# A change to a kernel

A Trainium2 kernel in Tile for eight cores. Each change is traced through the code before it is run; then its result is given, and at the end why.

## The inputs

From the reference program:

~~~python
kernel_name = 'mk_xattn_ffn_d1_seqx_r4_768578'
~~~

The reference program's inputs, by name, type and shape, before any split over the cores:

~~~text
x: bfloat16 [4, 512, 256]
ctx_1024: bfloat16 [4, 512, 256]
L0_xattn_Wq: bfloat16 [256, 256]
L0_xattn_bq: bfloat16 [256]
L0_xattn_Wk: bfloat16 [256, 256]
L0_xattn_bk: bfloat16 [256]
L0_xattn_Wv: bfloat16 [256, 256]
L0_xattn_bv: bfloat16 [256]
L0_xattn_Wo: bfloat16 [256, 256]
L0_xattn_bo: bfloat16 [256]
L0_ffn_norm_w: bfloat16 [256]
L0_ffn_wq: bfloat16 [256, 2048]
L0_ffn_keys: bfloat16 [8, 64, 2, 128]
L0_ffn_expert_down: bfloat16 [4096, 256]
L0_ffn_expert_up: bfloat16 [4096, 256]
~~~

## The kernel

This version passes the check below.

~~~python
import concourse.bass as bass
import concourse.tile as tile
from concourse import mybir
from concourse.masks import make_identity
dt = mybir.dt
A = mybir.AluOpType
AF = mybir.ActivationFunctionType
F32, F32R, BF16, F16, I32 = dt.float32, dt.float32r, dt.bfloat16, dt.float16, dt.int32
AX = mybir.AxisListType
EPS = 1e-5
SHIFT = 4.0
REC_MIN, REC_MAX = 1.0 / 60000, 20.0
SPLIT = (32, 0, 16, 0, 32, 0, 32, 16)
R8 = ("core_a", "core_b", "hbm")
def input_shard_spec():
    return {
        "x": (("core_a", "core_b"), "hbm", None),
        "ctx_1024": (("core_a", "core_b"), None, None),
        "L0_ffn_wq": (None, R8),
        "L0_ffn_keys": (R8, None, None, None),
        "L0_ffn_expert_down": (R8, None),
    }
def kernel(tc, ins, outs):
    nc = tc.nc
    with tc.sbuf_pool(name="cst", bufs=1) as cst, tc.sbuf_pool(name="wk", bufs=2) as wk, tc.psum_pool(
        name="ps", bufs=1
    ) as pp:
        with tc.manual_schedule():
            unsafe = body(tc, ins, outs, cst, wk, pp, False)
        with tc.If(unsafe > 0):
            with tc.manual_schedule():
                body(tc, ins, outs, cst, wk, pp, True)
def body(tc, ins, outs, cst, wk, pp, safe):
    nc = tc.nc
    V, S, G, T = nc.vector, nc.scalar, nc.gpsimd, nc.tensor
    x_in = ins["x"][0]
    c_in = ins["ctx_1024"][0]
    GROUPS = [list(range(8))]
    def sb(name, shape, d=BF16, tag=None):
        return cst.tile(shape, d, name=name, **({"tag": tag} if tag else {}))
    def pbig(name="big"):
        return pp.tile([128, 1024], F32, name=name, tag="big", bufs=2)
    def pone(d=F32, n=512):
        return pp.tile([128, n], d, name="one", tag="one", bufs=3)
    def pacc(name):
        return pp.tile([128, 512], F32, name=name, tag="acc", bufs=1)
    xs = sb("xs", [128, 2, 256])
    cs = sb("cs", [128, 4, 256])
    w_k, w_q, w_v, w_o = (sb(n, [128, 2, 256]) for n in ("w_k", "w_q", "w_v", "w_o"))
    rows = sb("rows", [4, 256])
    borow = sb("borow", [1, 256])
    nwb = sb("nwb", [128, 256])
    wq2 = sb("wq2", [128, 2, 256])
    keys = sb("keys", [64, 256])
    dn = sb("dn", [128, 4, 256])
    up = sb("up", [128, 32, 256])
    def ld(eng, t, src):
        eng.dma_start(out=t, in_=src)
    def wsrc(n):
        return ins[n].rearrange("(k p) n -> p k n", p=128)
    ld(nc.sync, xs[:], x_in.rearrange("(n p) d -> p n d", p=128))
    ld(nc.scalar, w_q[:], wsrc("L0_xattn_Wq"))
    ld(nc.sync, cs[:], c_in.rearrange("(n p) d -> p n d", p=128))
    ld(nc.sync, w_k[:], wsrc("L0_xattn_Wk"))
    for i, n in enumerate(("L0_xattn_bq", "L0_xattn_bk", "L0_xattn_bv", "L0_ffn_norm_w")):
        ld(nc.sync, rows[i : i + 1, :], ins[n][:].unsqueeze(0))
    ld(nc.sync, w_v[:], wsrc("L0_xattn_Wv"))
    ld(nc.sync, keys[:], ins["L0_ffn_keys"].rearrange("h n p d -> (h n) (p d)"))
    ld(nc.sync, wq2[:], wsrc("L0_ffn_wq"))
    ld(nc.sync, w_o[:], wsrc("L0_xattn_Wo"))
    ld(nc.sync, borow[:], ins["L0_xattn_bo"][:].unsqueeze(0))
    ld(nc.sync, dn[:], ins["L0_ffn_expert_down"].rearrange("(a b) d -> b a d", b=128))
    ld(nc.sync, nwb[:], ins["L0_ffn_norm_w"][:].unsqueeze(0).broadcast_to([128, 256]))
    usrc = ins["L0_ffn_expert_up"].rearrange("(j p) d -> p j d", j=32)
    def load_up():
        for i in range(2):
            ld(nc.scalar, up[:, 16 * i : 16 * i + 16, :], usrc[:, 16 * i : 16 * i + 16, :])
    zer = sb("zer", [128, 512], BF16)
    V.memset(zer[:], 0.0)
    idb = sb("idb", [128, 128], BF16)
    make_identity(nc, idb[:])
    mhalf = sb("mhalf", [128, 2], F32)
    V.memset(mhalf[:], -0.5)
    nshift = sb("nshift", [128, 1], F32)
    V.memset(nshift[:], -SHIFT)
    m0 = sb("m0", [128, 8], F32)
    V.memset(m0[:], 1.0)
    avg = sb("avg", [128, 128], BF16)
    V.memset(avg[:], -1.0 / 256)
    idf = sb("idf", [128, 128], F32)
    make_identity(nc, idf[:])
    def warm(k):
        ps = pone()
        for _ in range(k):
            T.matmul(ps[:], zer[:, 0:128], zer[:], start=True, stop=True)
    warm(4)
    xmv = sb("xmv", [128, 2, 2], F32)
    xve = sb("xve", [128, 2], F32)
    xrs = sb("xrs", [128, 2], F32)
    xT = sb("xT", [128, 2, 256])
    xps = pone(BF16, 1024)
    for n in range(2):
        for k in range(2):
            T.transpose(xps[:, 256 * k + 128 * n : 256 * k + 128 * n + 128], xs[:, n, 128 * k : 128 * k + 128], idb[:])
    for n in range(2):
        st = wk.tile([128, 6], F32, name="st")
        V.bn_stats(st[:], xs[:, n, :])
        V.bn_aggr(xmv[:, n, :], st[:])
        if n == 0:
            V.tensor_copy(xT[:].rearrange("p k t -> p (k t)"), xps[:, 0:512])
    V.tensor_scalar(xve[:], xmv[:, :, 1], EPS, None, A.add)
    G.tensor_tensor(xrs[:], xve[:], mhalf[:], A.pow)
    msk = sb("msk", [128, 8], F32)
    G.affine_select(out=m0[:], in_=m0[:], pattern=[[-16, 8]], compare_op=A.is_ge, fill=0.0, base=0, channel_multiplier=1)
    G.affine_select(out=msk[:], in_=m0[:], pattern=[[16, 8]], compare_op=A.is_ge, fill=0.0, base=15, channel_multiplier=-1)
    vaug = sb("vaug", [128, 4, 16, 17], F16)
    G.memset(vaug[:], 1.0)
    qp = pbig("qp")
    qp1 = pacc("qp1")
    for dst, lhs in (
        (qp[:, 0:256], [avg[:], avg[:]]),
        (qp[:, 256:512], [xT[:, k, 0:128] for k in range(2)]),
        (qp1[:, 0:256], [xT[:, k, 128:256] for k in range(2)]),
    ):
        for k in range(2):
            T.matmul(dst, lhs[k], w_q[:, k, :], start=(k == 0), stop=(k == 1))
    cT = sb("cT", [128, 2, 512], tag="ev0")
    for k in range(2):
        ps = pone(BF16, 1024)
        for n in range(4):
            T.transpose(ps[:, 128 * n : 128 * n + 128], cs[:, n, 128 * k : 128 * k + 128], idb[:])
        S.copy(cT[:, k, :], ps[:, 0:512])
    bcol = sb("bcol", [128, 2, 4], F32)
    bps = pone(BF16, 1024)
    for g in range(2):
        T.transpose(bps[:, 4 * g : 4 * g + 4], rows[:, 128 * g : 128 * g + 128], idb[:4, :4])
    kT = sb("kT", [128, 2, 512], F32R, tag="ev1")
    qbd = sb("qbd", [128, 2, 2, 8, 128], F32R, tag="sh4")
    qT = sb("qT", [128, 2, 128], F32)
    xsum = sb("xsum", [128, 2], F32)
    wmean = sb("wmean", [128, 256], F32)
    qrow = wk.tile([128, 2, 256], F32, name="qrow", tag="gs", bufs=3)
    def kproj(g):
        ps = pone()
        for k in range(2):
            T.matmul(ps[:], w_k[:, k, 128 * g : 128 * g + 128], cT[:, k, :], start=(k == 0), stop=(k == 1))
        S.activation(kT[:, g, :], ps[:], AF.Identity, bias=bcol[:, g, 1:2])
    V.tensor_scalar(xsum[:], xmv[:, :, 0], 256.0, None, A.mult)
    V.tensor_copy(wmean[:], qp[:, 0:256])
    def qnorm(n):
        V.scalar_tensor_tensor(
            qrow[:, n, :], wmean[:], xsum[:, n : n + 1], qp1[:, 0:256] if n else qp[:, 256:512], A.mult, A.add
        )
        V.tensor_scalar(qrow[:, n, :], qrow[:, n, :], xrs[:, n : n + 1], None, A.mult)
        ps = pone()
        for g in range(2):
            T.transpose(ps[:, 128 * g : 128 * g + 128], qrow[:, n, 128 * g : 128 * g + 128], idf[:])
        return ps
    qt0 = qnorm(0)
    V.tensor_copy(bcol[:], bps[:, 0:8].rearrange("p (g f) -> p g f", g=2))
    kproj(0)
    kproj(1)
    for g in range(2):
        for hf in range(2):
            V.scalar_tensor_tensor(
                qbd[:, 0, g, 4 * hf : 4 * hf + 4],
                qt0[:, 128 * g : 128 * g + 128].unsqueeze(1).broadcast_to([128, 4, 128]),
                bcol[:, g, 0:1],
                msk[:, 4 * hf : 4 * hf + 4].unsqueeze(2).broadcast_to([128, 4, 128]),
                A.add,
                A.mult,
            )
    def qbd1():
        qt1 = qnorm(1)
        for g in range(2):
            V.tensor_scalar(qT[:, g, :], qt1[:, 128 * g : 128 * g + 128], bcol[:, g, 0:1], None, A.add)
            G.tensor_tensor(
                qbd[:, 1, g],
                qT[:, g, :].unsqueeze(1).broadcast_to([128, 8, 128]),
                msk[:].unsqueeze(2).broadcast_to([128, 8, 128]),
                A.mult,
            )
    iop = sb("iop", [128, 128, 4], BF16)
    iok = sb("iok", [128, 64], I32)
    Ps = {}
    ops = {}
    def block(b):
        if safe:
            return
        n, g, kb = b // 8, b // 4 % 2, b % 4
        if b % 4 == 0:
            Ps[n, g] = wk.tile([128, 4, 8, 128], F16, name="P", bufs=4)
        ps = pbig()
        for hf in range(2):
            T.matmul(
                ps[:, 512 * hf : 512 * hf + 512],
                kT[:, g, 128 * kb : 128 * kb + 128],
                qbd[:, n, g, 4 * hf : 4 * hf + 4, :],
                start=True,
                stop=True,
            )
        S.activation(Ps[n, g][:, kb].rearrange("p h t -> p (h t)"), ps[:], AF.Exp, bias=nshift[:], scale=0.25)
    def rowmax_attention(n):
        ops[n] = pacc("ops")
        buf = wk.tile([128, 4096], F16, name="P", tag="P", bufs=4)
        idh, pq, pt = buf[:, 0:128], buf[:, 512:1024], buf[:, 1024:1536]
        V.tensor_copy(idh, idb[:])
        mx = wk.tile([128, 1], F32, name="mx")
        for hh in range(16):
            g, h = hh // 8, hh % 8
            ps = pbig()
            T.matmul(ps[:, 0:512], qbd[:, n, g, h, :], kT[:, g, :], start=True, stop=True)
            V.tensor_reduce(mx[:], ps[:, 0:512], AX.X, A.max)
            V.tensor_scalar(mx[:], mx[:], -0.25, None, A.mult)
            S.activation(pq, ps[:, 0:512], AF.Exp, bias=mx[:], scale=0.25)
            tp = pp.tile([128, 2048], F16, name="big", tag="big", bufs=2)
            for kb in range(4):
                T.transpose(tp[:, 128 * kb : 128 * kb + 128], pq[:, 128 * kb : 128 * kb + 128], idh)
            V.tensor_copy(pt, tp[:, 0:512])
            for kb in range(4):
                T.matmul(
                    ops[n][:, 17 * hh : 17 * hh + 17], pt[:, 128 * kb : 128 * kb + 128], vaug[:, kb, hh, :], start=(kb == 0), stop=(kb == 3)
                )
    def pv(n, g, h0=0, h1=8):
        if safe:
            if g == 1:
                rowmax_attention(n)
            return
        if n not in ops:
            ops[n] = pacc("ops")
        for h in range(h0, h1):
            hh = 8 * g + h
            for kb in range(4):
                T.matmul(ops[n][:, 17 * hh : 17 * hh + 17], Ps[n, g][:, kb, h, :], vaug[:, kb, hh, :], start=(kb == 0), stop=(kb == 3))
    def values(n):
        ps = pone()
        for k in range(2):
            T.matmul(ps[:, 0:256], cT[:, k, 128 * n : 128 * n + 128], w_v[:, k, :], start=(k == 0), stop=(k == 1))
        V.tensor_copy(vaug[:, n, :, 0:16], ps[:, 0:256].rearrange("p (h d) -> p h d", h=16))
    wqT = sb("wqT", [128, 2, 2, 128])
    kyT = sb("kyT", [128, 2, 64])
    wpay = sb("wpay", [128, 2, 256])
    ew = sb("ew", [128, 8, 2, 2, 2, 64], tag="sh7")
    def fold1():
        ps = pone(BF16, 1024)
        for p in range(2):
            for k in range(2):
                i = 2 * p + k
                T.transpose(ps[:, 128 * i : 128 * i + 128], wq2[:, k, 128 * p : 128 * p + 128], idb[:])
            T.transpose(ps[:, 512 + 64 * p : 576 + 64 * p], keys[:, 128 * p : 128 * p + 128], idb[:64, :64])
        V.tensor_copy(kyT[:].rearrange("d p n -> d (p n)"), ps[:, 512:640])
        V.tensor_copy(wqT[:].rearrange("d p k e -> d (p k e)"), ps[:, 0:512])
    def fold2():
        ps = pone()
        for k in range(2):
            for p in range(2):
                i = 2 * k + p
                T.matmul(ps[:, 64 * i : 64 * i + 64], wqT[:, p, k, :], kyT[:, p, :], start=True, stop=True)
        for k in range(2):
            sl = slice(128 * k, 128 * k + 128)
            V.tensor_scalar(wpay[:, 0, sl], ps[:, sl], bcol[:, k, 3:4], None, A.mult)
            V.scalar_tensor_tensor(wpay[:, 1, sl], ps[:, sl], bcol[:, k, 3:4], wpay[:, 0, sl], A.mult, A.subtract)
        dst = ew[:].rearrange("q r a k p n -> q r (a k p n)")
        src = wpay[:].rearrange("q a f -> q (a f)")
        with tc.collective(replica_groups=GROUPS, shared_outs=[dst], sems=1) as cc:
            (recv,) = cc.sems
            cc.remote_dma_broadcast_einops(dst, src, remote_sem=recv, repeat="R p f -> S p R f")
            cc.wait_inc(recv, 16, acquire=[dst])
    dpay = sb("dpay", [128, 2, 4, 128])
    ed = sb("ed", [128, 8, 2, 4, 128])
    def down1():
        ps = pone(BF16, 1024)
        for k in range(2):
            for a in range(4):
                i = 4 * k + a
                T.transpose(ps[:, 128 * i : 128 * i + 128], dn[:, a, 128 * k : 128 * k + 128], idb[:])
        return ps
    def down2(ps):
        V.tensor_copy(dpay[:].rearrange("d k j p -> d (k j p)"), ps[:])
        dst = ed[:].rearrange("q r k j p -> q r (k j p)")
        src = dpay[:].rearrange("q k j p -> q (k j p)")
        with tc.collective(replica_groups=GROUPS, shared_outs=[dst], sems=1) as cc:
            (recv,) = cc.sems
            cc.remote_dma_broadcast_einops(dst, src, remote_sem=recv, repeat="R p f -> S p R f")
            cc.wait_inc(recv, 16, acquire=[dst])
    wor = sb("wor", [128, 2, 257], F32R)
    wm = sb("wm", [128, 2], F32)
    xc = sb("xc", [128, 2, 256], F32)
    bvr = sb("bvr", [128, 2, 128])
    ones = sb("ones", [1, 128])
    V.memset(ones[:], 1.0)
    bb = sb("bb", [128, 256], F32)
    def bias(dst, start, stop):
        T.matmul(dst, ones[:], borow[:], start=start, stop=False)
        for k in range(2):
            T.matmul(dst, bvr[:, k, :], w_o[:, k, :], start=False, stop=stop and k == 1)
    def base(n, dst):
        T.matmul(dst, idb[:], xs[:, n, :], start=True, stop=False)
        bias(dst, False, False)
    def prep_o():
        G.tensor_copy(wor[:, :, 0:256], w_o[:])
        V.tensor_reduce(wm[:], w_o[:], AX.X, A.add)
        V.tensor_scalar(wor[:, :, 256], wm[:], 1.0 / 256, None, A.mult)
    xb = wk.tile([128, 2, 256], F32, name="xb", tag="gs", bufs=3)
    def center1():
        ps = pone()
        bias(ps[:, 0:256], True, True)
        V.tensor_copy(bb[:], ps[:, 0:256])
        for n in range(2):
            G.tensor_tensor(xb[:, n, :], xs[:, n, :], bb[:], A.add)
    def center2():
        mvs = []
        for n in range(2):
            st = wk.tile([128, 6], F32, name="st")
            V.bn_stats(st[:], xb[:, n, :])
            mv = wk.tile([128, 2], F32, name="mv")
            mvs.append(mv)
            V.bn_aggr(mv[:], st[:])
        for n in range(2):
            G.tensor_tensor(xc[:, n, :], xb[:, n, :], mvs[n][:, 0:1].broadcast_to([128, 256]), A.subtract)
    xnTb = sb("xnTb", [128, 2, 256], BF16)
    yhT = sb("yhT", [128, 2, 2, 128])
    ylT = sb("ylT", [128, 2, 2, 128])
    comb = sb("comb", [128, 2], F32)
    wsc = sb("wsc", [128, 2], F32)
    s89 = sb("s89", [128, 2], F32)
    V.memset(s89[:], 8.0 / 9)
    for c in range(8):
        if SPLIT[c]:
            t0 = 32 * (c % 4)
            V.memset(s89[t0 : t0 + SPLIT[c], c // 4 : c // 4 + 1], 1.0)
    pqc = sb("pqc", [128, 32, 128])
    dcol = sb("dcol", [128, 8, 128])
    oT = sb("oT", [128, 2, 2, 128], F32R)
    pks = {}
    decs = {}
    recs = sb("recs", [128, 2, 16], F32)
    flag = sb("flag", [128, 4], F32)
    def range_check():
        V.tensor_reduce(flag[:, 0:1], recs[:].rearrange("p n h -> p (n h)"), AX.X, A.max)
        V.tensor_reduce(flag[:, 1:2], recs[:].rearrange("p n h -> p (n h)"), AX.X, A.min)
        V.tensor_scalar(flag[:, 2:3], flag[:, 0:1], REC_MAX, None, A.is_gt)
        V.scalar_tensor_tensor(flag[:, 3:4], flag[:, 1:2], REC_MIN, flag[:, 2:3], A.is_lt, A.add)
    def chain(n):
        ov = ops[n][:, 0:272].rearrange("p (h e) -> p h e", e=17)
        rec = recs[:, n, :]
        V.reciprocal(rec, ov[:, :, 16])
        o = wk.tile([128, 256], F32, name="o")
        V.tensor_tensor(
            o[:].rearrange("p (h d) -> p h d", h=16), ov[:, :, 0:16], rec.unsqueeze(2).broadcast_to([128, 16, 16]), A.mult
        )
        ps = pone()
        for k in range(2):
            T.transpose(ps[:, 128 * k : 128 * k + 128], o[:, 128 * k : 128 * k + 128], idf[:])
        yield
        V.tensor_copy(oT[:, n].rearrange("p k t -> p (k t)"), ps[:, 0:256])
        pa = pone()
        for k in range(2):
            T.matmul(pa[:, 0:257], oT[:, n, k, :], wor[:, k, :], start=(k == 0), stop=(k == 1))
        yield
        y = wk.tile([128, 256], F32, name="y")
        V.scalar_tensor_tensor(y[:], pa[:, 0:256], pa[:, 256:257], xc[:, n, :], A.subtract, A.add)
        pt = pone()
        for k in range(2):
            T.transpose(pt[:, 128 * k : 128 * k + 128], y[:, 128 * k : 128 * k + 128], idf[:])
        yield
        ptv = pt[:, 0:256].rearrange("p (k t) -> p k t", k=2)
        V.tensor_copy(yhT[:, n], ptv)
        V.tensor_tensor(ylT[:, n], ptv, yhT[:, n], A.subtract)
        pk = pks[n] = wk.tile([128, 16, 64], F32, name="pk")
        sps = []
        for p in range(2):
            sp = pone()
            sps.append(sp)
            i = 0
            for t, hl in ((yhT, 0), (yhT, 1), (ylT, 0)):
                for k in range(2):
                    T.matmul(sp[:], t[:, n, k, :], ew[:, :, hl, k, p, :], start=(i == 0), stop=(i == 5))
                    i += 1
            if p == 0:
                yield
        st = wk.tile([128, 6], F32, name="st")
        V.bn_stats(st[:], y[:])
        mv = wk.tile([128, 2], F32, name="mv")
        V.bn_aggr(mv[:], st[:])
        rs = wk.tile([128, 1], F32, name="rs")
        V.tensor_scalar(rs[:], mv[:, 1:2], 1.0 + EPS, EPS * EPS, A.mult, A.add)
        G.tensor_tensor(comb[:, n : n + 1], rs[:], mhalf[:, 0:1], A.pow)
        G.tensor_tensor(wsc[:, n : n + 1], comb[:, n : n + 1], s89[:, n : n + 1], A.mult)
        yn = wk.tile([128, 256], F32, name="yn", bufs=1)
        G.tensor_tensor(yn[:], y[:], comb[:, n : n + 1].broadcast_to([128, 256]), A.mult)
        yb = wk.tile([128, 256], BF16, name="yb")
        G.tensor_tensor(yb[:], yn[:], nwb[:], A.mult)
        yield
        for p in range(2):
            if p:
                yield
            V.scalar_tensor_tensor(
                pk[:, 8 * p : 8 * p + 8, :].bitcast(I32),
                sps[p][:].rearrange("p (a b) -> p a b", b=64).bitcast(I32),
                -64,
                iok[:].unsqueeze(1).broadcast_to([128, 8, 64]),
                A.bitwise_and,
                A.bitwise_or,
            )
        yield
        pt = pone(BF16, 1024)
        for k in range(2):
            T.transpose(pt[:, 128 * k : 128 * k + 128], yb[:, 128 * k : 128 * k + 128], idb[:])
        S.copy(xnTb[:, :, 128 * n : 128 * n + 128], pt[:, 0:256].rearrange("p (k t) -> p k t", k=2))
        yield
    dTs = {}
    def route(n):
        pk = pks[n]
        v = wk.tile([128, 16, 16], F32, name="v")
        def top16(dst, src, tmp, i0, cnt):
            for i in range(cnt):
                V.max(dst[:, i0 + i, 0:8], src[:, i0 + i, :])
            for i in range(cnt):
                V.match_replace(tmp[:, i, :], dst[:, i0 + i, 0:8], src[:, i0 + i, :], -3.0e38)
            for i in range(cnt):
                V.max(dst[:, i0 + i, 8:16], tmp[:, i, :])
        for i0 in range(0, 16, 2):
            if i0 % 4 == 0:
                pk2 = wk.tile([128, 4, 64], F32, name="pk2", bufs=1)
            top16(v, pk, pk2[:, i0 % 4 : i0 % 4 + 2, :], i0, 2)
            yield
        v1 = v[:, 0:8, :]
        v2 = v[:, 8:16, :]
        lb = wk.tile([128, 5, 8], F32, name="lb")
        i1 = wk.tile([128, 8, 16], I32, name="i1")
        i2 = wk.tile([128, 8, 16], I32, name="i2")
        c0 = wk.tile([128, 8], F32, name="c0")
        c1 = wk.tile([128, 8], F32, name="c1")
        c = wk.tile([128, 8], F32, name="c")
        u = wk.tile([128, 8, 16], F32, name="u")
        sm = wk.tile([128, 8, 62], F32, name="sm", bufs=1)
        ei = wk.tile([128, 8, 62], I32, name="ei", bufs=1)
        sp = wk.tile([128, 8, 62], F32, name="sp", bufs=1)
        sls = []
        off = 0
        for a0, na, nb in ((0, 2, 16), (2, 2, 5), (4, 4, 3), (8, 8, 1)):
            sls.append((slice(off, off + na * nb), a0, na, nb))
            off += na * nb
        def pairs(dst, x, y, g, op):
            sl, a0, na, nb = sls[g]
            shp = [128, 8, na, nb]
            V.tensor_tensor(
                dst[:, :, sl].rearrange("p h (a b) -> p h a b", a=na),
                x[:, :, a0 : a0 + na].unsqueeze(3).broadcast_to(shp),
                y[:, :, 0:nb].unsqueeze(2).broadcast_to(shp),
                op,
            )
        for i, (a, b) in enumerate(((3, 3), (15, 0), (0, 15), (7, 1), (1, 7))):
            V.tensor_tensor(lb[:, i, :], v1[:, :, a], v2[:, :, b], A.add)
        V.tensor_scalar(i1[:], v1.bitcast(I32), 63, 6, A.bitwise_and, A.logical_shift_left)
        V.tensor_reduce(c0[:], lb[:].rearrange("p i h -> p h i"), AX.X, A.max)
        V.tensor_scalar(i2[:], v2.bitcast(I32), 63, None, A.bitwise_and)
        V.tensor_scalar(c1[:], c0[:], 65.0 / 64, None, A.mult)
        pairs(ei, i1, i2, 3, A.bitwise_or)
        V.scalar_tensor_tensor(c[:], c0[:], 63.0 / 64, c1[:], A.mult, A.min)
        pairs(ei, i1, i2, 2, A.bitwise_or)
        V.tensor_tensor(u[:], v1, c[:].unsqueeze(2).broadcast_to([128, 8, 16]), A.subtract)
        pairs(ei, i1, i2, 1, A.bitwise_or)
        yield
        pairs(sm, u, v2, 0, A.add)
        for g in (3, 2, 1):
            pairs(sm, u, v2, g, A.add)
        pairs(ei, i1, i2, 0, A.bitwise_or)
        yield
        w = wk.tile([128, 8, 16], F32, name="w")
        for hh in range(2):
            hs = slice(4 * hh, 4 * hh + 4)
            V.scalar_tensor_tensor(
                sp[:, hs, :].rearrange("p a b -> p (a b)").bitcast(I32),
                sm[:, hs, :].rearrange("p a b -> p (a b)").bitcast(I32),
                -4096,
                ei[:, hs, :].rearrange("p a b -> p (a b)"),
                A.bitwise_and,
                A.bitwise_or,
            )
        yield
        for h0 in (0, 4):
            sp2 = wk.tile([128, 4, 62], F32, name="sp2", bufs=1)
            top16(w, sp, sp2, h0, 4)
            yield
        dec = decs[n] = wk.tile([128, 3, 128], BF16, name="dec")
        di = wk.tile([128, 2, 128], I32, name="di", bufs=1)
        ws = wk.tile([128, 8, 16], F32, name="ws")
        wf = w[:].rearrange("p h k -> p (h k)")
        V.tensor_scalar(di[:, 0, :], wf.bitcast(I32), 127, None, A.bitwise_and)
        V.tensor_scalar(di[:, 1, :], wf.bitcast(I32), 0xF80, 7, A.bitwise_and, A.logical_shift_right)
        V.tensor_tensor(ws[:], w[:], c[:].unsqueeze(2).broadcast_to([128, 8, 16]), A.add)
        V.tensor_copy(dec[:, 0:2, :], di[:])
        V.tensor_scalar(dec[:, 2, :], ws[:].rearrange("p h k -> p (h k)"), 0.0, wsc[:, n : n + 1], A.max, A.mult)
        ps = pone(BF16, 1024)
        dTs[n] = dT = wk.tile([128, 3, 128], BF16, name="dT")
        for i in (0, 1, 2):
            T.transpose(ps[:, 128 * i : 128 * i + 128], dec[:, i, :], idb[:])
        V.tensor_copy(dT[:].rearrange("p a b -> p (a b)"), ps[:, 0:384])
        yield
    gel = sb("gel", [128, 256, 32], BF16, tag="sh4")
    hid = sb("hid", [128, 256, 32], BF16, tag="sh7")
    def hidden(n):
        ts = slice(128 * n, 128 * n + 128)
        for j in range(0, 32, 8):
            ps = pbig("H")
            for i in range(8):
                for k in range(2):
                    T.matmul(
                        ps[:, 128 * i : 128 * i + 128], ed[:, (j + i) // 4, k, i % 4, :], xnTb[:, k, ts], start=(k == 0), stop=(k == 1)
                    )
            S.activation(gel[:, ts, j : j + 8].rearrange("p t j -> p j t"), ps[:].rearrange("p (j t) -> p j t", j=8), AF.Gelu)
            yield
    AB = {}
    def wrow(c, mul=G):
        n, ts = c // 4, slice(32 * (c % 4), 32 * (c % 4) + 32)
        Boh = wk.tile([128, 8, 32, 4], BF16, name="Boh", bufs=4)
        V.tensor_tensor(Boh[:], iop[:, 0:32, :].unsqueeze(1).broadcast_to([128, 8, 32, 4]), col(n, ts, 1, 32), A.is_equal)
        Bw = wk.tile([128, 8, 32, 4], BF16, name="Bw", bufs=4)
        mul.tensor_tensor(Bw[:], Boh[:], col(n, ts, 2, 32), A.mult)
        Aoh = wk.tile([128, 4096], BF16, name="Aoh", tag="P", bufs=4)
        gs = wk.tile([128, 32, 32], BF16, name="gs", bufs=3)
        AB[c] = (Aoh, Bw, gs)
    def col(n, ts, i, m):
        d = dTs[n][:, i, ts].rearrange("p (a b) -> p a b", b=4)
        return d.unsqueeze(2).broadcast_to([128, d.shape[1], m, 4])
    def acol(c, t):
        m = SPLIT[c]
        Aoh = AB[c][0]
        if t < m:
            return Aoh[:, 0 : 128 * m].rearrange("p (a q b) -> p a q b", q=128, b=4)[:, t // 4, :, t % 4]
        return Aoh[:, 128 * t : 128 * t + 128]
    def onehot_dve(c):
        n, t0, m = c // 4, 32 * (c % 4), SPLIT[c]
        V.tensor_tensor(
            AB[c][0][:, 0 : 128 * m].rearrange("p (a q b) -> p a q b", q=128, b=4),
            iop[:].unsqueeze(1).broadcast_to([128, m // 4, 128, 4]),
            col(n, slice(t0, t0 + m), 0, 128),
            A.is_equal,
        )
    def dcols(c, eng):
        n, t0 = c // 4, 32 * (c % 4)
        (eng.copy if eng is S else eng.tensor_copy)(dcol[0:32, c, :], decs[n][t0 : t0 + 32, 0, :])
    def onehot_act(c):
        d = dcol[:, c, :]
        for i in range(SPLIT[c], 32, 8):
            ps = pbig("pq")
            for f in range(2):
                t = i + 4 * f
                T.matmul(ps[:, 512 * f : 512 * f + 512], d, pqc[:, t : t + 4, :], start=True, stop=True)
            S.activation(AB[c][0][:, 128 * i : 128 * i + 1024], ps[:], AF.Derivative_Erf, scale=16.0)
            yield
    def gates(c):
        Bw, gs = AB[c][1:]
        gps = pbig("G")
        for t in range(32):
            T.matmul(gps[:, 32 * t : 32 * t + 32], acol(c, t), Bw[:, t // 4, :, t % 4], start=True, stop=True)
        S.copy(gs[:].rearrange("p t j -> p (t j)"), gps[:])
    def gates_last(c):
        Bw, gs = AB[c][1:]
        gps = pbig("G")
        for t in range(32):
            T.matmul(gps[:, 32 * t : 32 * t + 32], acol(c, t), Bw[:, t // 4, :, t % 4], start=True, stop=True)
            if t == 15:
                S.copy(gs[:, 0:16, :].rearrange("p t j -> p (t j)"), gps[:, 0:512])
        gmul(c, V, 0, 16)
        hs = slice(32 * c + 16, 32 * c + 32)
        V.tensor_tensor(hid[:, hs, :], gps[:, 512:1024].rearrange("p (t j) -> p t j", j=32), gel[:, hs, :], A.mult)
    def gmul(c, mul, t0=0, m=32):
        hs = slice(32 * c + t0, 32 * c + t0 + m)
        mul.tensor_tensor(hid[:, hs, :], AB[c][2][:, t0 : t0 + m, :], gel[:, hs, :], A.mult)
    accs, everys = {}, {}
    cnt = sb("cnt", [1, 1], I32)
    poT = sb("poT", [128, 2, 128])
    V.memset(poT[:], 0.0)
    def residual(n):
        acc = accs[n] = pone() if n else pacc("acc")
        base(n, acc[:, 0:256])
        for k in range(2):
            T.matmul(acc[:, 0:256], oT[:, n, k, :], wor[:, k, 0:256], start=False, stop=False)
    def experts(n, m):
        for j in range(32):
            T.matmul(
                accs[n][0:m, 0:256], hid[:, 128 * n : 128 * n + m, j], up[:, j, :], start=False, stop=(m == 128 and j == 31)
            )
            if j % 8 == 7:
                yield
    def experts_t(n, a):
        po = pacc("po")
        for k in range(2):
            for j in range(32):
                T.matmul(
                    po[:, 128 * k + a : 128 * k + 128],
                    up[:, j, 128 * k : 128 * k + 128],
                    hid[:, 128 * n + a : 128 * n + 128, j],
                    start=(j == 0),
                    stop=(j == 31),
                )
            V.tensor_copy(poT[:, k, a:128], po[:, 128 * k + a : 128 * k + 128])
        for k in range(2):
            T.matmul(accs[n][:, 128 * k : 128 * k + 128], poT[:, k, :], idb[:], start=False, stop=(k == 1))
    def finish(n, eng):
        acc = accs[n]
        m = 256 if n else 257
        fin = wk.tile([128, m], BF16, name=f"fin{n}", bufs=1)
        cp = eng.copy if eng is S else eng.tensor_copy
        cp(fin[:, 0:256], acc[:, 0:256])
        if n == 0:
            cp(fin[:, 256:257], flag[:, 3:4])
        every = everys[n] = sb(f"every{n}", [128, 8, m], tag=f"ev{n}")
        with tc.collective(replica_groups=GROUPS, shared_outs=[every[:]], sems=1) as cc:
            (recv,) = cc.sems
            cc.remote_dma_broadcast_einops(every[:], fin[:], remote_sem=recv, repeat="R p f -> S p R f")
            cc.wait_inc(recv, 16, acquire=[every[:]])
        dst = outs[0].rearrange("b s d -> (b s) d").rearrange("(r n p) d -> n p r d", r=8, n=2)
        nc.sync.dma_start(out=dst[n], in_=every[:, :, 0:256])
    def count_flags():
        G.memset(flag[:, 1:2], 1.0)
        V.tensor_reduce(flag[:, 0:1], everys[0][:, :, 256], AX.X, A.max)
        ps = pone()
        T.matmul(ps[0:1, 0:1], flag[:, 0:1], flag[:, 1:2], start=True, stop=True)
        V.tensor_copy(cnt[:], ps[0:1, 0:1])
    def adv(g, k=1):
        for _ in range(k):
            next(g, None)
    G.iota(iop[:], [[1, 128], [0, 4]], base=0, channel_multiplier=0, allow_small_or_imprecise_dtypes=True)
    G.iota(iok[:], [[1, 64]], base=0, channel_multiplier=0)
    G.tensor_copy(bvr[:], bcol[:, :, 2:3].broadcast_to([128, 2, 128]))
    block(0)
    block(1)
    block(2)
    qbd1()
    block(3)
    values(0)
    values(1)
    block(4)
    values(2)
    values(3)
    block(5)
    fold1()
    block(6)
    fold2()
    pv(0, 0, 0, 4)
    block(7)
    pv(0, 0, 4, 8)
    center1()
    block(8)
    prep_o()
    center2()
    pv(0, 1)
    block(9)
    dps = down1()
    c0, c1 = chain(0), chain(1)
    adv(c0)
    down2(dps)
    block(10)
    adv(c0)
    block(11)
    adv(c0)
    block(12)
    adv(c0)
    block(13)
    adv(c0)
    block(14)
    r0, r1 = route(0), route(1)
    h0, h1 = hidden(0), hidden(1)
    adv(c0)
    adv(r0, 2)
    pv(1, 0)
    block(15)
    adv(c0)
    load_up()
    adv(r0, 1)
    pv(1, 1)
    adv(c0)
    G.memset(dcol[:], 0.0)
    G.memset(dcol[32:33], 1.0)
    G.tensor_copy(pqc[:], idb[:, 0:32].unsqueeze(2).broadcast_to([128, 32, 128]))
    G.iota(pqc[32:33], [[0, 32], [-1, 128]], base=0, channel_multiplier=0, allow_small_or_imprecise_dtypes=True)
    adv(r0, 1)
    adv(c1)
    adv(h0)
    adv(r0, 1)
    adv(c1)
    adv(h0)
    adv(r0, 2)
    adv(c1)
    adv(h0)
    adv(r0)
    adv(c1, 2)
    adv(h0)
    adv(r0, 2)
    adv(c1, 2)
    adv(r0, 1)
    adv(c1)
    adv(h1, 9)
    if not safe:
        range_check()
    else:
        V.memset(flag[:], 0.0)
    adv(r0, 100)
    a1, a2, a3, a5, a7 = (onehot_act(c) for c in (1, 2, 3, 5, 7))
    dcols(1, S)
    wrow(0)
    wrow(1)
    dcols(2, G)
    dcols(3, G)
    adv(a1, 9)
    onehot_dve(0)
    wrow(2)
    onehot_dve(2)
    wrow(3)
    gates(0)
    gmul(0, G)
    adv(a2, 1)
    gates(1)
    adv(a2, 9)
    gmul(1, G)
    adv(r1, 4)
    adv(a3, 2)
    gates(2)
    adv(a3, 9)
    gmul(2, G)
    gates(3)
    residual(0)
    x0, x1 = experts(0, 128), experts(1, 64)
    adv(r1, 6)
    gmul(3, V)
    adv(x0, 3)
    adv(r1, 100)
    dcols(5, S)
    dcols(7, S)
    wrow(4)
    onehot_dve(4)
    wrow(5, V)
    adv(a5, 1)
    adv(x0, 9)
    finish(0, S)
    adv(a5, 9)
    wrow(6)
    gates(4)
    onehot_dve(6)
    wrow(7, V)
    gates(5)
    gmul(4, G)
    adv(a7, 9)
    onehot_dve(7)
    gmul(5, V)
    gates(6)
    gmul(6, V)
    residual(1)
    adv(x1, 2)
    gates_last(7)
    adv(x1, 9)
    experts_t(1, 64)
    finish(1, V)
    if safe:
        return None
    count_flags()
    return nc.values_load(cnt[:], min_val=0, max_val=256)
~~~

## The check

Each version is built for the chip and then run in the instruction-level simulator with its race detector on. The run must end, and the outputs must be finite and agree with the reference within bounds. A version can fail by a data race, a semaphore race, a deadlock, NaN or inf, wrong values, a read of memory that it has not written, or a refusal by the build. The simulator fills memory that was never written with NaN and refuses most reads of bytes that still belong to an earlier tile. Tile gives a tile its slot at its first write; tiles of one tag take their slots in the order in which the code first writes them, while other ready work may be reordered; a deadlock over slots is found when the kernel is built.

## Change 1, to the kernel above

~~~diff
--- before.py
+++ after.py
@@ -290,13 +290,10 @@
     ones = sb("ones", [1, 128])
     V.memset(ones[:], 1.0)
     bb = sb("bb", [128, 256], F32)
-    def bias(dst, start, stop):
-        T.matmul(dst, ones[:], borow[:], start=start, stop=False)
-        for k in range(2):
-            T.matmul(dst, bvr[:, k, :], w_o[:, k, :], start=False, stop=stop and k == 1)
-    def base(n, dst):
-        T.matmul(dst, idb[:], xs[:, n, :], start=True, stop=False)
-        bias(dst, False, False)
+    def bias(dst, start, stop, m=128):
+        T.matmul(dst, ones[:, 0:m], borow[:], start=start, stop=False)
+        for k in range(2):
+            T.matmul(dst, bvr[:, k, 0:m], w_o[:, k, :], start=False, stop=stop and k == 1)
     def prep_o():
         G.tensor_copy(wor[:, :, 0:256], w_o[:])
         V.tensor_reduce(wm[:], w_o[:], AX.X, A.add)
@@ -308,16 +305,12 @@
         V.tensor_copy(bb[:], ps[:, 0:256])
         for n in range(2):
             G.tensor_tensor(xb[:, n, :], xs[:, n, :], bb[:], A.add)
-    def center2():
-        mvs = []
-        for n in range(2):
-            st = wk.tile([128, 6], F32, name="st")
-            V.bn_stats(st[:], xb[:, n, :])
-            mv = wk.tile([128, 2], F32, name="mv")
-            mvs.append(mv)
-            V.bn_aggr(mv[:], st[:])
-        for n in range(2):
-            G.tensor_tensor(xc[:, n, :], xb[:, n, :], mvs[n][:, 0:1].broadcast_to([128, 256]), A.subtract)
+    def center2(n):
+        st = wk.tile([128, 6], F32, name="st")
+        V.bn_stats(st[:], xb[:, n, :])
+        mv = wk.tile([128, 2], F32, name="mv")
+        V.bn_aggr(mv[:], st[:])
+        G.tensor_tensor(xc[:, n, :], xb[:, n, :], mv[:, 0:1].broadcast_to([128, 256]), A.subtract)
     xnTb = sb("xnTb", [128, 2, 256], BF16)
     yhT = sb("yhT", [128, 2, 2, 128])
     ylT = sb("ylT", [128, 2, 2, 128])
@@ -570,51 +563,54 @@
     def gmul(c, mul, t0=0, m=32):
         hs = slice(32 * c + t0, 32 * c + t0 + m)
         mul.tensor_tensor(hid[:, hs, :], AB[c][2][:, t0 : t0 + m, :], gel[:, hs, :], A.mult)
-    accs, everys = {}, {}
+    accs, everys, pos, fins = {}, {}, {}, {}
     cnt = sb("cnt", [1, 1], I32)
     poT = sb("poT", [128, 2, 128])
-    V.memset(poT[:], 0.0)
     def residual(n):
         acc = accs[n] = pone() if n else pacc("acc")
-        base(n, acc[:, 0:256])
+        T.matmul(acc[:, 0:256], idb[:], xs[:, n, :], start=True, stop=False)
+        bias(acc[:, 0:256], False, False)
         for k in range(2):
             T.matmul(acc[:, 0:256], oT[:, n, k, :], wor[:, k, 0:256], start=False, stop=False)
-    def experts(n, m):
+    def experts(n):
         for j in range(32):
-            T.matmul(
-                accs[n][0:m, 0:256], hid[:, 128 * n : 128 * n + m, j], up[:, j, :], start=False, stop=(m == 128 and j == 31)
-            )
+            T.matmul(accs[n][:, 0:256], hid[:, 128 * n : 128 * n + 128, j], up[:, j, :], start=False, stop=(j == 31))
             if j % 8 == 7:
                 yield
-    def experts_t(n, a):
-        po = pacc("po")
+    def experts_t(n, a, m, eng):
+        po = pos[n] = pos.get(n) or pacc("po")
+        cp = eng.copy if eng is S else eng.tensor_copy
         for k in range(2):
             for j in range(32):
                 T.matmul(
-                    po[:, 128 * k + a : 128 * k + 128],
+                    po[:, 128 * k + a : 128 * k + a + m],
                     up[:, j, 128 * k : 128 * k + 128],
-                    hid[:, 128 * n + a : 128 * n + 128, j],
+                    hid[:, 128 * n + a : 128 * n + a + m, j],
                     start=(j == 0),
                     stop=(j == 31),
                 )
-            V.tensor_copy(poT[:, k, a:128], po[:, 128 * k + a : 128 * k + 128])
-        for k in range(2):
-            T.matmul(accs[n][:, 128 * k : 128 * k + 128], poT[:, k, :], idb[:], start=False, stop=(k == 1))
-    def finish(n, eng):
-        acc = accs[n]
-        m = 256 if n else 257
-        fin = wk.tile([128, m], BF16, name=f"fin{n}", bufs=1)
+        cp(poT[:, :, a : a + m], po[:, 0:256].rearrange("p (k t) -> p k t", k=2)[:, :, a : a + m])
+    def add_t(n, a, m):
+        for k in range(2):
+            T.matmul(accs[n][a : a + m, 128 * k : 128 * k + 128], poT[:, k, a : a + m], idb[:], start=False, stop=(k == 1))
+    def finish(n, eng, a=0, m=128):
+        w = 256 if n else 257
+        if a == 0:
+            fins[n] = wk.tile([128, w], BF16, name=f"fin{n}", bufs=1)
+        fin = fins[n][a : a + m]
         cp = eng.copy if eng is S else eng.tensor_copy
-        cp(fin[:, 0:256], acc[:, 0:256])
+        cp(fin[:, 0:256], accs[n][a : a + m, 0:256])
         if n == 0:
             cp(fin[:, 256:257], flag[:, 3:4])
-        every = everys[n] = sb(f"every{n}", [128, 8, m], tag=f"ev{n}")
-        with tc.collective(replica_groups=GROUPS, shared_outs=[every[:]], sems=1) as cc:
+        if a == 0:
+            everys[n] = sb(f"every{n}", [128, 8, w], tag=f"ev{n}")
+        every = everys[n][a : a + m]
+        with tc.collective(replica_groups=GROUPS, shared_outs=[every], sems=1) as cc:
             (recv,) = cc.sems
-            cc.remote_dma_broadcast_einops(every[:], fin[:], remote_sem=recv, repeat="R p f -> S p R f")
-            cc.wait_inc(recv, 16, acquire=[every[:]])
+            cc.remote_dma_broadcast_einops(every, fin, remote_sem=recv, repeat="R p f -> S p R f")
+            cc.wait_inc(recv, 16, acquire=[every])
         dst = outs[0].rearrange("b s d -> (b s) d").rearrange("(r n p) d -> n p r d", r=8, n=2)
-        nc.sync.dma_start(out=dst[n], in_=every[:, :, 0:256])
+        nc.sync.dma_start(out=dst[n][a : a + m], in_=every[:, :, 0:256])
     def count_flags():
         G.memset(flag[:, 1:2], 1.0)
         V.tensor_reduce(flag[:, 0:1], everys[0][:, :, 256], AX.X, A.max)
@@ -640,20 +636,20 @@
     block(5)
     fold1()
     block(6)
+    center1()
     fold2()
-    pv(0, 0, 0, 4)
     block(7)
-    pv(0, 0, 4, 8)
-    center1()
+    pv(0, 0)
     block(8)
     prep_o()
-    center2()
+    center2(0)
     pv(0, 1)
     block(9)
     dps = down1()
     c0, c1 = chain(0), chain(1)
     adv(c0)
     down2(dps)
+    center2(1)
     block(10)
     adv(c0)
     block(11)
@@ -671,30 +667,31 @@
     block(15)
     adv(c0)
     load_up()
-    adv(r0, 1)
+    adv(c0)
+    adv(r0, 3)
+    adv(h0)
     pv(1, 1)
-    adv(c0)
     G.memset(dcol[:], 0.0)
     G.memset(dcol[32:33], 1.0)
     G.tensor_copy(pqc[:], idb[:, 0:32].unsqueeze(2).broadcast_to([128, 32, 128]))
     G.iota(pqc[32:33], [[0, 32], [-1, 128]], base=0, channel_multiplier=0, allow_small_or_imprecise_dtypes=True)
+    adv(c1)
+    adv(r0, 1)
+    adv(c1)
+    adv(r0, 1)
+    adv(h0)
+    adv(c1)
     adv(r0, 1)
     adv(c1)
     adv(h0)
+    adv(c1)
+    adv(r0, 2)
+    adv(h0)
+    adv(c1)
     adv(r0, 1)
     adv(c1)
-    adv(h0)
-    adv(r0, 2)
     adv(c1)
-    adv(h0)
-    adv(r0)
-    adv(c1, 2)
-    adv(h0)
-    adv(r0, 2)
-    adv(c1, 2)
-    adv(r0, 1)
-    adv(c1)
-    adv(h1, 9)
+    adv(h1, 4)
     if not safe:
         range_check()
     else:
@@ -724,8 +721,9 @@
     gmul(2, G)
     gates(3)
     residual(0)
-    x0, x1 = experts(0, 128), experts(1, 64)
-    adv(r1, 6)
+    residual(1)
+    x0 = experts(0)
+    adv(r1, 7)
     gmul(3, V)
     adv(x0, 3)
     adv(r1, 100)
@@ -734,10 +732,9 @@
     wrow(4)
     onehot_dve(4)
     wrow(5, V)
-    adv(a5, 1)
+    adv(a5, 9)
     adv(x0, 9)
     finish(0, S)
-    adv(a5, 9)
     wrow(6)
     gates(4)
     onehot_dve(6)
@@ -747,14 +744,18 @@
     adv(a7, 9)
     onehot_dve(7)
     gmul(5, V)
+    warm(2)
     gates(6)
     gmul(6, V)
-    residual(1)
-    adv(x1, 2)
+    warm(3)
     gates_last(7)
-    adv(x1, 9)
-    experts_t(1, 64)
-    finish(1, V)
+    warm(2)
+    experts_t(1, 0, 64, S)
+    add_t(1, 0, 64)
+    finish(1, S, 0, 64)
+    experts_t(1, 64, 64, V)
+    add_t(1, 64, 64)
+    finish(1, V, 64, 64)
     if safe:
         return None
     count_flags()
~~~

### Trace

1. Diff in order.
   - `base` is removed and `bias` gains `m` (never passed).
   - `center2` is split per n: tags `st`, `mv`, buffers `xb`, `xc`.
   - `poT`'s memset goes.
   - `residual` inlines `base`; `experts` loses `m`.
   - `experts_t(n, a, m, eng)` reuses one `po` in tag `acc`. New `add_t` writes `accs[n][a:a+m]`.
   - `finish` works on partition slices of `fins` and `everys` (tags `ev0`, `ev1`).
   - The schedule moves `center1`, `pv(0, 0)`, `center2(1)`, the `c0`/`r0`/`h0`/`c1` advances, `pv(1, 1)`, `residual(1)`, `a5`, and adds `warm` calls. The tail runs in two halves of 64 tokens.

2. `center2(0)` runs after block(8), `center2(1)` after `down2`. Who reads `xc` first? `chain(n)` reads `xc[:, n, :]` on its third advance. For n=0 that is after block(11); for n=1 it is far later. `center1()` now stands before `fold2()`; it needs `bvr` (written by `G.tensor_copy(bvr[:], ...)` before block(0)), `borow` and `w_o`, all written earlier. No gap there.

3. Generator counts. `chain` yields 8 times. `c0` is advanced once after `down1`, once after each of blocks 10 to 13 (five), sixth after block 14, seventh after block 15, eighth after `load_up()`. So `xnTb[:, :, 0:128]` is written before the new first `adv(h0)`. `c1` gets eight single advances before `adv(h1, 4)`. `hidden` yields at j=0, 8, 16, 24; `h0` gets one advance before `pv(1, 1)` and three after. All four H tiles are produced for each n. Nothing is left unrun.

4. `route(0)`: i0=0 and 2 need `pk` from the sixth `c0` advance, which precedes `adv(r0, 2)`. i0=8 needs the p=1 half, written by the seventh advance, earlier than the fifth `r0` advance. This holds.

5. PSUM tag `one`, 3 slots. `accs[1]` now holds one from `residual(1)` until the second `finish(1)`. In that span `route(1)` takes one for its transposes, the `warm` calls take one each and `count_flags` one. At least two slots serve short tiles, each drained by an earlier reader. Tag `acc`, 1 slot: `ops[1]` is last read in `chain(1)`'s first advance, then `accs[0]`, then `po` after `finish(0, S)` reads `accs[0]`. The order is consistent.

6. `experts_t(1, 0, 64, S)`: k=0 writes `po[:, 0:64]`, k=1 writes `po[:, 128:192]` with `start=True` at j=0. The Trainium skill's PSUM page says such a start clears bits of the whole bank in the written quadrants but not the data. The k=0 group has ended, so its sums survive. The second call writes columns 64:128 and 192:256 in the same way. The copies take only columns `a : a + m`, and `add_t` reads exactly `poT[:, k, a : a + m]`; the lost memset covered nothing that is now read.

7. `add_t(1, 64, 64)` has a 64-column stationary operand and output at partitions 64:128, a legal column tile position. It adds with `start=False` onto columns 0:256 written by `residual(1)`, whose first matmul started all 128 partitions. No other start lands in that bank in between: `warm` uses other slots. The sum stands.

8. `finish(1, S, 0, 64)` creates `fins[1]` and `everys[1]`; the call at a=64 reuses them under the same keys. The halves are disjoint partitions, and the output rows `dst[n][a : a + m]` are disjoint too. How the collective treats a partition slice in `shared_outs` is not in the printed lines.

9. Slots of `cst`, bufs=1: `gel` has tag `sh4`, shared with `qbd`. `gel`'s first write is `S.activation(gel[:, ts, j : j + 8]...)` in `hidden(0)`'s first advance, which now stands before `pv(1, 1)`. Does anything still read `qbd` after that? In the body with `safe` False, `block(15)` holds the last read of `qbd`, and `pv` reads only `Ps` and `vaug`. That body is sound on this point.

10. The second body is built too: `with tc.If(unsafe > 0)` calls `body(..., True)`. There `block` returns at once, and `pv(n, 1)` calls `rowmax_attention(n)`, whose loop runs `T.matmul(ps[:, 0:512], qbd[:, n, g, h, :], kT[:, g, :], ...)` for hh=0 to 15. So `pv(1, 1)` reads `qbd[:, 1]` sixteen times, all after the new `adv(h0)`. Before the change, `pv(1, 1)` came before every `adv(h0)`, so `qbd` was dead when `gel` was first written.

11. Follow it in order. ScalarE meets `gel`'s write for j=0. `gel` needs the only `sh4` slot, and `qbd` is released only after all its accessors, the hh=15 matmul of `rowmax_attention(1)` included. TensorE has issued the sixteen matmuls of H (tag `big`, slot 0) and goes on to hh=0, taking `big` slot 1. VectorE reduces it; then `S.activation(pq, ...)` must run for hh=0, which stands behind the `gel` activation on ScalarE. The `tp` transposes of hh=0 read `pq` and do not proceed; hh=1 cannot proceed either, as H and ps(0) hold both `big` slots. So hh=15 never runs, `qbd` is never released and `gel` never gets its slot.

12. Could reordering break the cycle? If ScalarE were free to run `pq` ahead of `gel`, one `big` slot would be enough for the whole loop, since each ps is read out before its `tp` is first written. However, the body is traced under `tc.manual_schedule()`, whose name and purpose are to keep the written order. The printed lines do not show any lookahead there. With written order kept, the cycle is on the build-time path and does not depend on `unsafe` at run time.

13. Other shared tags in the safe body: `hid` on `sh7` with `ew`, last read in `chain(1)`'s sps matmuls, long before `gmul(0, G)`. `every0` on `ev0` with `cT`, last read in `values(3)`. `every1` on `ev1` with `kT`, last read in `pv(1, 1)`, far before `finish(1, S, 0, 64)`. `Aoh` and `buf` on tag `P` with 4 slots: `buf` of n=1 is finished before `wrow(0)`. Only `sh4` is crossed.

14. Weighing. The fault is the safe body's `adv(h0)` before `pv(1, 1)`: `gel` claims the slot of `qbd` while `qbd` still has readers in program order. Tile guards the slot, so it would not appear as a stale read but as a wait on a release that comes later, found when the kernel is built. The sliced collective is a smaller uncertainty and would come after. The forecast is a deadlock over the `sh4` slot, with some room for a pass if the builder lets `pq` overtake `gel`.

Verdict before the run: it deadlocks (chance of passing: 10 in 100).

### Result

The version deadlocked.

~~~text
concourse.bass_interp.DeadlockException: Deadlock detected!
Tile gel_1856 (needed by I-2291, InstActivation from kernel.py::506) is waiting for a slot of tag 'sh4' of pool 'cst' (bufs=1); all of that tag's slots are held by qbd_1798.
If the tiles on a line above must be live at the same time, raise bufs= for their tag or give some of them another tag.
Core 0, ins I-2300, InstActivation from kernel.py::215 deadlocked waiting for instruction I-2291, InstActivation from kernel.py::506 to start in instruction I-2300
Core 0, ins I-2302, InstMatmult from kernel.py::218 deadlocked waiting for instruction I-2300, InstActivation from kernel.py::215 to complete in instruction I-2302
Core 0, ins I-2303, InstMatmult from kernel.py::218 deadlocked waiting for instruction I-2300, InstActivation from kernel.py::215 to complete in instruction I-2303
Core 0, ins I-2303, InstMatmult from kernel.py::218 deadlocked waiting for instruction I-2302, InstMatmult from kernel.py::218 to start in instruction I-2303
Core 0, ins I-2304, InstMatmult from kernel.py::218 deadlocked waiting for instruction I-2303, InstMatmult from kernel.py::218 to start in instruction I-2304
Core 0, ins I-2305, InstMatmult from kernel.py::218 deadlocked waiting for instruction I-2304, Ins
~~~

## Trying a fix

Steps 10 and 11 found this fault: `gel_1856`, needed by activation I-2291, waits for tag `sh4`, held by `qbd_1798`; I-2300, the `pq` activation, waits for I-2291 to start. The message is cut after I-2305. The repair must put `pv(1, 1)` before the first `adv(h0)`.

~~~diff
--- before.py
+++ after.py
@@ -670,6 +670,6 @@
     adv(c0)
     adv(r0, 3)
+    pv(1, 1)
     adv(h0)
-    pv(1, 1)
     G.memset(dcol[:], 0.0)
     G.memset(dcol[32:33], 1.0)
~~~

In both bodies every read of `qbd` now precedes the first write of `gel`, so the `sh4` slot can be released. Advance counts stay the same, and `ops[1]` is still complete before the first `adv(c1)`. No tile is added. The remaining risk is the tail: two collectives on partition halves of `every1`, and additions into partition halves of `accs[1]`. These look ordered, so a pass is more likely than not. Chance of passing: 77 in 100.

The patched version was refused by the build.

~~~text
(Matmult: I-474)Source Kernel "test_kernel:timed_kernel"File "kernel.py",line 352 [INTERNAL_ERROR] [NCC_IXCG864] ISA check failed - Please open a support ticket at https:/issues/new. You may also be able to obtain more information using the 'XLA_IR_DEBUG' and 'XLA_HLO_DEBUG' environment variables.
~~~

### A second try, on top of the first

The first try's cause holds: the `sh4` deadlock is gone, and a build refusal that it hid now shows. Counting from line 506, `gel`'s activation, line 352 is `T.matmul(pa[:, 0:257], oT[:, n, k, :], wor[:, k, :], ...)`; the message names I-474, a Matmult that fails an ISA check, but no rule. The change did not touch this line, so what in the change set the refusal off is not shown. Both operands are `F32R`, and it is the only such matmul with an odd count: 257. Its k=1 row also starts 257 * 4 = 1028 bytes into `wor`, no multiple of 8. The likely cause is this odd shape. A repair can give even rows and an even count: 258 columns, the last a written copy of the mean.

~~~diff
--- before.py
+++ after.py
@@ -284,5 +284,5 @@
             cc.remote_dma_broadcast_einops(dst, src, remote_sem=recv, repeat="R p f -> S p R f")
             cc.wait_inc(recv, 16, acquire=[dst])
-    wor = sb("wor", [128, 2, 257], F32R)
+    wor = sb("wor", [128, 2, 258], F32R)
     wm = sb("wm", [128, 2], F32)
     xc = sb("xc", [128, 2, 256], F32)
@@ -298,5 +298,5 @@
         G.tensor_copy(wor[:, :, 0:256], w_o[:])
         V.tensor_reduce(wm[:], w_o[:], AX.X, A.add)
-        V.tensor_scalar(wor[:, :, 256], wm[:], 1.0 / 256, None, A.mult)
+        V.tensor_scalar(wor[:, :, 256:258], wm[:].unsqueeze(2).broadcast_to([128, 2, 2]), 1.0 / 256, None, A.mult)
     xb = wk.tile([128, 2, 256], F32, name="xb", tag="gs", bufs=3)
     def center1():
@@ -350,5 +350,5 @@
         pa = pone()
         for k in range(2):
-            T.matmul(pa[:, 0:257], oT[:, n, k, :], wor[:, k, :], start=(k == 0), stop=(k == 1))
+            T.matmul(pa[:, 0:258], oT[:, n, k, :], wor[:, k, :], start=(k == 0), stop=(k == 1))
         yield
         y = wk.tile([128, 256], F32, name="y")
~~~

The output still fits one bank, 258 of 512 columns, and `y` reads the same columns 0:256 and 256:257 with the same values. Column 257 is written before it is read. `wor` grows by 8 bytes per partition, before any padding. The weak point is that the starting kernel passed with 257 columns, so the rule behind the refusal is inferred. The partition halves of the tail also remain unproven, which keeps the chance below even. Chance of passing: 36 in 100.

The patched version passed the check.

The run confirms that the deadlock and the refusal are gone; the patched version was not run on a chip. The `sh4` patch cures the fault but gives up issuing the first piece of `hidden(0)` ahead of `pv(1, 1)`. "The repair must put" is too strong: only the safe body needs that order. A tag of its own for `gel` would also end the wait for the slot, but it takes 16 KiB more in each partition, and no run shows that this fits. No run separates the 258 columns from the even rows, and the ISA rule remains a guess.

## Why change 1 failed

Tag `sh4` has one slot in pool `cst`. Under the check it is stated that a tile takes its slot at its first write; the message shows that `qbd` still held it. Before the change every `pv(1, 1)`, the safe body's included, preceded every `adv(h0)`. After it, the safe body's `pv(1, 1)` still has reads of `qbd` to come, and they depend on the `pq` activation, which stands behind the first write of `gel` on ScalarE.

The build then refused the `F32R` matmul of `chain`, and it accepted the same product over 258 columns with rows of 258 elements. The likely rule is an even count or an even row for `F32R`. No message states it, and the starting kernel passed with 257 columns, so the printed lines do not explain why the refusal appeared only in the changed kernel.

On a chip. The build stops while the instructions are being ordered, so no program exists and nothing reaches a chip.

The trace in hindsight. The forecast of a deadlock was right; it did not foresee the ISA refusal behind it. Steps 10 and 11 decided it. Step 5 is false twice. It counts, within the span of `accs[1]`, "`count_flags` one", but `count_flags()` comes after the second `finish(1, ...)`, the last reader. It says "each drained by an earlier reader", but a `warm` tile has matmul writes and no reader.

Step 12 rested on a guess about `tc.manual_schedule()`; the activation of `pq` waiting for that of `gel` to start settles it here. Step 8's doubt about sliced collectives is settled for the check: the patched version keeps the sliced `finish` and passes.

To carry over. When a call that first writes a tile of a bufs=1 shared tag is moved earlier, list every access to the tag's previous tile in each body that is built, fallback under `tc.If` included, and check that all of them still come first, or that none left behind waits, through its engine, its inputs or the slot of a tile it writes, for that first write. Do the same when such an access is moved later.
